# A change to a kernel

A Trainium2 kernel in Tile for eight cores. Each change is traced through the code before it is run; then its result is given, and at the end why.

## The inputs

From the reference program:

~~~python
kernel_name = 'mk_decoder_preln_d1_seqx_r4_8e9115'
~~~

The reference program's inputs, by name, type and shape, before any split over the cores:

~~~text
x: bfloat16 [2, 1024, 256]
ctx_1024: bfloat16 [2, 77, 256]
L0_attn_Wc_down: bfloat16 [256, 128]
L0_attn_Wq_up: bfloat16 [128, 256]
L0_attn_Wkv_up: bfloat16 [128, 32]
L0_attn_Wc_proj: bfloat16 [256, 256]
L0_xattn_W_qkv: bfloat16 [256, 768]
L0_xattn_b_qkv: bfloat16 [768]
L0_xattn_W_out: bfloat16 [256, 256]
L0_xattn_b_out: bfloat16 [256]
L0_ffn_gate_w: bfloat16 [14, 256]
L0_ffn_w1: bfloat16 [14, 256, 512]
L0_ffn_b1: bfloat16 [14, 512]
L0_ffn_w2: bfloat16 [14, 512, 256]
L0_ffn_b2: bfloat16 [14, 256]
~~~

## The kernel

This version passes the check below. Parts that the changes do not touch are left out, as marked.

~~~python
import numpy as np
import ml_dtypes
import concourse.bass as bass
from concourse import mybir
from concourse.dve_ops import TENSOR_ADD_SAT
BF = mybir.dt.bfloat16
F32 = mybir.dt.float32
U16 = mybir.dt.uint16
AF = mybir.ActivationFunctionType
OP = mybir.AluOpType
AX = mybir.AxisListType
I32 = mybir.dt.int32
F16 = mybir.dt.float16
ET = mybir.EngineType
BIG = 3.0e38
RZ_MIN, RZ_MAX = 1.0e-28, 1.0e28
class Plan:
    HOP = {"pe": 0.2, "act": 0.15, "dve": 0.14, "pool": 0.14, "ext": 0.0}
    def __init__(self, free, slots):
        self.ops, self.wr, self.rd = [], {}, {}
        self.free, self.slots, self.floor = dict(free), slots, 0.0
    def ext(self, key, t):
        self.add("ext", 0.0, None, (), (key,), at=t)
    def add(self, eng, dur, fn, r, w, b=0.0, at=0.0, slots=True, nb=0.0):
        o = dict(eng=eng, dur=dur, fn=fn, b=b, nb=nb, at=max(at, self.floor if eng != "ext" else 0.0), i=len(self.ops), pre={}, suc=[], ps=[])
        for k in list(r) + list(w):
# ... lines 27 to 44 left out
        ops = self.ops
# ... lines 46 to 110 left out
def input_shard_spec():
    return {"x": ("core_a", None, None), "ctx_1024": ("core_a", None, None)}
def kernel(tc, ins, outs):
# ... lines 114 to 127 left out
    ):
        def c(shape, dt, name):
            return cst.tile(shape, dt, name=name)
        SB_ = [po.tile([128, 1024], F32, name=f"S{i}") for i in range(2)]
        MB_ = [po.tile([128, 512], F32, name=f"M{i}") for i in range(2)]
        rot = {"s": 0, "m": 0}
        def smt():
            rot["s"] += 1
            return SB_[rot["s"] % 2]
        def misc():
            rot["m"] += 1
            return MB_[rot["m"] % 2]
        def w_(shape, dt, name):
            return wk.tile(shape, dt, name=name, tag=name)
        with tc.manual_schedule():
# ... lines 143 to 179 left out
            V = c([128, 8, 17], BF, "V")
# ... lines 181 to 185 left out
            PT = {}
# ... lines 187 to 231 left out
            KT = c([128, 8, 128], BF, "KT")
# ... lines 233 to 238 left out
            wkv = c([128, 2, 32], BF, "wkv")
            bT = c([128, 60], F32, "bT")
            ctxT = c([128, 2, 77], BF, "ctxT")
            k2T = c([128, 2, 77], BF, "k2T")
            k2z = c([128, 2, 8, 77], BF, "k2z")
            gT = c([128, 2, 14], F32, "gT")
            gsum = c([128, 1], F32, "gsum")
            gmn = c([128, 1], F32, "gmn")
            gwc = c([128, 256], F32, "gwc")
            x1 = c([128, 2, 256], F32, "x1")
            x2 = c([128, 2, 256], F32, "x2")
            x1b = c([128, 2, 256], F32, "x1b")
            hh = c([128, 2, 256], F32, "hh")
            hb = c([128, 2, 256], F32, "hb")
            xnb = c([128, 2, 256], BF, "xnb")
            rzs = c([128, 4, 16], F32, "rzs")
            OH = c([128, 2, 2, 14], BF, "OH")
            GT = c([128, 2, 2, 14], BF, "GT")
            fi = c([128, 2, 2], F32, "fi")
            wts = c([128, 2, 2], F32, "wts")
            mine = c([128, 2, 256], BF, "mine")
            O = [po.tile([128, 512], F32, name=f"O{t}") for t in range(2)]
            P = O[0][:, 384:440]
            pl = Plan({"act": 2.7, "pool": 2.6, "dve": 0.8, "pe": 0.4}, {"S:": 2, "M:": 2, "N:": 1})
            A = pl.add
            where = {}
            def bank(k):
                return {"S": SB_, "M": MB_, "N": O[1:]}[k[0]][where[k]]
            def bfv(k, n):
                return bank(k)[:].bitcast(BF)[:, 0:n * 128].rearrange("p (a b) -> p a b", b=128)
            def ev(eng, dst, src, r, w, n, b=0.0):
                if eng == "act":
                    A("act", n / 1200 + 0.051, lambda: nc.scalar.copy(dst, src()), r, w, b)
                else:
                    A("dve", n / 960 + 0.065, lambda: nc.vector.tensor_copy(dst, src()), r, w, b)
            def ix(i):
                return i if i < 2 else (i - 6 if i >= 8 else i + 2)
# ... lines 276 to 279 left out
            def f():
                for k in range(2):
                    nc.tensor.transpose(bfv("M:wt", 2)[:, k, :], wcd[:, k, :], ident[:])
# ... lines 283 to 287 left out
            def f():
                for k in range(2):
                    nc.tensor.matmul(bank("S:wq")[:, k * 512:k * 512 + 256], wcTc[:, k * 128:(k + 1) * 128], wqu[:], start=True, stop=True)
            A("pe", 0.43, f, ["wcTc", "wqu"], ["S:wq"])
            def f():
                for k in range(2):
                    nc.tensor.matmul(bank("S:wq")[:, 256 + k * 512:288 + k * 512], wcTc[:, k * 128:(k + 1) * 128], wkvu[:], start=True, stop=True)
# ... lines 295 to 298 left out
            def stats(i, key):
                src = xt[:, i, :] if i < 8 else xo[:, i - 8, :]
                A("dve", 0.335, lambda: nc.vector.bn_stats(stx[:, ix(i), :], src), [key], [f"st{i}"])
                A("dve", 0.075, lambda: nc.vector.bn_aggr(mvx[:, ix(i), :], stx[:, ix(i), :]), [f"st{i}"], [f"mv{i}"])
            def rstds(ids, b=0.0):
                lo, hi = min(map(ix, ids)), max(map(ix, ids)) + 1
                ks = [f"mv{i}" for i in ids]
                A("act", 0.19, lambda: nc.scalar.activation(lnx[:, lo:hi], mvx[:, lo:hi, 1], AF.Ln, bias=eps[:]), ks + ["eps"],
                  [f"ln{i}" for i in ids], b)
                A("act", 0.1, lambda: nc.scalar.activation(rsx[:, lo:hi], lnx[:, lo:hi], AF.Exp, scale=-0.5), [f"ln{i}" for i in ids],
                  [f"rs{i}" for i in ids], b)
            def ktrans(j0, n, xkey, eng, b=0.0, pk="M:"):
                for j in range(j0, j0 + n, 2):
                    def f(j=j):
                        for jj in range(2):
                            for k in range(2):
                                nc.tensor.transpose(bfv(f"{pk}x{j}", 4)[:, k * 2 + jj, :], xt[:, j + jj, k * 128:(k + 1) * 128], ident[:])
                    A("pe", 0.4 if j < 4 else 0.27, f, [xkey, "ident"], [f"{pk}x{j}"], b)
                    ev(eng, xT[:, :, j * 128:(j + 2) * 128], lambda j=j: bfv(f"{pk}x{j}", 4).rearrange("p (k a) b -> p k (a b)", k=2),
                       [f"{pk}x{j}"], [f"xT{j}"], 256 if eng == "dve" else 512, b)
            def kproj(j0, n, eng, b=0.0):
                def f():
                    for jj in range(n):
                        for k in range(2):
                            nc.tensor.matmul(bank(f"M:k{j0}")[:, jj * 32:jj * 32 + 32], xT[:, k, (j0 + jj) * 128:(j0 + jj + 1) * 128],
                                             wkv[:, k, :], start=(k == 0), stop=(k == 1))
# ... lines 325 to 339 left out
            def krept(j0, n, eng, b=0.0):
                def f():
                    for jj in range(n):
                        nc.tensor.transpose(bfv(f"M:t{j0}", n)[:, jj, :], Krep[:, j0 + jj].rearrange("p g d -> p (g d)"), ident[:])
                A("pe", 0.1 * n, f, [f"Kr{j}" for j in range(j0, j0 + n)] + ["ident"], [f"M:t{j0}"], b)
                ev(eng, KT[:, j0:j0 + n, :], lambda: bfv(f"M:t{j0}", n), [f"M:t{j0}"], [f"KT{j}" for j in range(j0, j0 + n)],
                   128 * n // (2 if eng == "dve" else 1), b)
            xoT = [c([128, 2, 128], BF, f"xoT{t}") for t in range(2)]
            qn = [c([128, 256], BF, f"qn{t}") for t in range(2)]
            qT = [c([128, 2, 128], BF, f"qT{t}") for t in range(2)]
            def tr2(key, src, r, dst, w, eng, b=0.0):
                def f():
                    for k in range(2):
                        nc.tensor.transpose(bfv(key, 2)[:, k, :], src[:, k * 128:(k + 1) * 128], ident[:])
                A("pe", 0.15, f, r + ["ident"], [key], b)
                ev(eng, dst, lambda: bfv(key, 2), [key], w, 128 if eng == "dve" else 256, b)
            def queries(t, e1, e2, e3, b=0.0):
                qk = "M:" if t == 0 else "N:"
                tr2(f"N:xo{t}", xo[:, t, :], ["xo"], xoT[t][:], [f"xoT{t}"], e1, b)
                def f():
                    for k in range(2):
                        nc.tensor.matmul(bank(f"{qk}q{t}")[:, 0:256], xoT[t][:, k, :], wqc[:, k, :], start=(k == 0), stop=(k == 1))
# ... lines 362 to 402 left out
            NK = ["N:xo0", "N:qt0", "N:xo1", "N:q1", "N:qt1"]
            def attn(t, bb):
                def A(eng, dur, fn, r, w, b=0.0, slots=True):
                    pl.add(eng, dur, fn, r, w, slots=slots, b=bb)
                A("pe", 0.15, lambda: nc.tensor.matmul(O[t][:, 0:272], zer[:, 0:128], zer[:, 0:272], start=True, stop=False,
                                                       skip_group_check=True), ["zer"], [f"O{t}"] + (NK if t else []), slots=False)
                for j in range(4 * t + 4):
                    d = j - 4 * t
                    lo = max(0, 32 * d)
                    w = 128 - lo
                    st = {128: 256, 96: 256, 64: 128, 32: 64}[w]
                    n = min(8, 1024 // st)
                    name = f"d{d}" if d >= 0 else "ab"[j % 2]
                    for g0 in range(0, 8, n):
                        sk = f"S:a{t}.{j}.{g0}"
                        pk = [f"PT{name}.{g}" for g in range(g0, g0 + n, 4)]
                        def f(j=j, lo=lo, w=w, st=st, n=n, g0=g0, sk=sk):
                            Sv = bank(sk)[:, 0:n * st].rearrange("p (g s) -> p g s", g=n)[:, :, 0:2 * w]
                            for q in range(n):
                                nc.tensor.matmul(Sv[:, q, :], KT[:, j, :], qz[t][:, g0 + q, :, lo:128], start=True, stop=True)
                        A("pe", n * 2 * w / 1950 + 0.02, f, [f"KT{j}"] + [f"qz{t}.{g}" for g in range(g0, g0 + n, 2)], [sk])
                        def f(j=j, lo=lo, w=w, st=st, n=n, g0=g0, sk=sk):
                            Sv = bank(sk)[:, 0:n * st].rearrange("p (g s) -> p g s", g=n)[:, :, 0:2 * w]
                            dst = PT[t, j][:].rearrange("p (c g) w -> p g c w", c=2)[:, g0:g0 + n, :, lo:128]
                            nc.scalar.activation(dst, Sv.rearrange("p g (c w) -> p g c w", c=2), AF.Exp)
                        A("act", n * 2 * w / 1200 + 0.051, f, [sk], pk)
                        if d >= 0:
                            def f(j=j, lo=lo, n=n, g0=g0):
                                strip = PT[t, j][:].rearrange("p (c g) w -> p g c w", c=2)[:, g0:g0 + n, :, lo:lo + 32]
                                nc.vector.tensor_tensor(
                                    strip, strip, cmask[:].unsqueeze(1).unsqueeze(1).to_broadcast([128, n, 2, 32]), op=OP.min)
                            A("dve", n * 32 / 960 + 0.065, f, pk + ["cmask"], pk)
                        def f(j=j, n=n, g0=g0):
                            for g in range(g0, g0 + n):
                                for h in (g, 8 + g):
                                    nc.tensor.matmul(O[t][:, h * 17:(h + 1) * 17], PT[t, j][:, h, :], V[:, j, :],
                                                     start=False, stop=(j == 4 * t + 3), skip_group_check=True)
                        A("pe", n * 2 * 0.026, f, pk + [f"V{j}"] + ([f"Pz{d}"] if d > 0 else []) + [f"O{t}"], [f"O{t}"])
            def xprep(A):
                def f():
                    mb = bank("M:cx")[:].bitcast(BF)
                    nc.tensor.transpose(mb[:, 0:128], brow[:], ident[:])
                    for k in range(2):
                        nc.tensor.transpose(mb[:, 128 + k * 128:128 + k * 128 + 77], ctxs[0:77, k * 128:(k + 1) * 128],
                                            ident[0:77, 0:77])
                A("pe", 0.2, f, ["brow", "ctxs", "ident"], ["M:cx"])
                A("dve", 0.127, lambda: nc.vector.tensor_copy(bT[:], bank("M:cx")[:].bitcast(BF)[:, 0:60]), ["M:cx"], ["bT"])
                A("dve", 0.145, lambda: nc.vector.tensor_copy(
                    ctxT[:], bank("M:cx")[:].bitcast(BF)[:, 128:384].rearrange("p (k b) -> p k b", k=2)[:, :, 0:77]), ["M:cx"], ["ctxT"])
                def f():
                    for cc in range(2):
                        for k in range(2):
                            nc.tensor.matmul(bank("M:xk")[:, cc * 77:(cc + 1) * 77], wqkv[:, k, 256 + cc * 128:256 + (cc + 1) * 128],
                                             ctxT[:, k, :], start=(k == 0), stop=(k == 1))
                A("pe", 0.2, f, ["ctxT", "wqkv"], ["M:xk"])
                for cc in range(2):
                    A("dve", 0.205, lambda cc=cc: nc.vector.tensor_scalar(
                        k2T[:, cc, :], bank("M:xk")[:, cc * 77:(cc + 1) * 77], bT[:, 58 + cc:59 + cc], None, op0=OP.add),
                      ["M:xk", "bT"], [f"k2T{cc}"])
                    A("pool", 1.3, lambda cc=cc: nc.gpsimd.tensor_tensor(
                        k2z[:, cc], k2T[:, cc, :].unsqueeze(1).to_broadcast([128, 8, 77]), gm[:, :, 0:77], op=OP.mult),
                      [f"k2T{cc}"] + [f"gm{g}" for g in range(8)], [f"k2z{cc}"])
                def f():
                    for k in range(2):
                        nc.tensor.matmul(bank("M:xv")[0:77, 0:256], ctxT[:, k, :], wqkv[:, k, 512:768], start=(k == 0), stop=(k == 1))
                A("pe", 0.25, f, ["ctxT", "wqkv"], ["M:xv"])
                A("pool", 0.07, lambda: nc.gpsimd.memset(V2[:, :, 16:17], 1.0), [], ["v2o"])
                A("dve", 0.335, lambda: nc.vector.tensor_tensor(
                    V2[0:77, :, 0:16], bank("M:xv")[0:77, 0:256].rearrange("p (h d) -> p h d", h=16),
                    bvb[0:77].rearrange("p (h d) -> p h d", h=16), op=OP.add), ["M:xv", "bvb", "v2o"], ["V2"])
                A("pool", 0.23, lambda: nc.gpsimd.tensor_copy(identf[:], ident[:]), ["ident"], ["identf"])
                A("dve", 0.335, lambda: nc.vector.reduce_sum(gsum[:], gw[:], axis=AX.X), ["gw"], ["gsum"])
                A("dve", 0.07, lambda: nc.vector.tensor_scalar(gmn[:], gsum[:], 1.0 / 256, None, op0=OP.mult), ["gsum"], ["gmn"])
                A("dve", 0.263, lambda: nc.vector.tensor_scalar(gwc[:], gw[:], gmn[:], None, op0=OP.subtract), ["gw", "gmn"], ["gwc"])
                def f():
                    for k in range(2):
                        nc.tensor.transpose(bank("M:gt")[:, k * 128:(k + 1) * 128], gwc[:, k * 128:(k + 1) * 128], identf[:])
                A("pe", 0.4, f, ["gwc", "identf"], ["M:gt"])
                A("dve", 0.094, lambda: nc.vector.tensor_copy(
                    gT[:], bank("M:gt")[:, 0:256].rearrange("p (k b) -> p k b", k=2)[:, :, 0:14]), ["M:gt"], ["gT"])
                A("pool", 0.09, lambda: nc.gpsimd.iota(iota[:], pattern=[[1, 14]], base=0, channel_multiplier=0,
                                                       allow_small_or_imprecise_dtypes=True), [], ["iota"])
                A("pool", 0.135, lambda: nc.gpsimd.memset(tri[:], 1.0), [], ["tri0"])
                A("pool", 0.24, lambda: nc.gpsimd.affine_select(
                    tri[:], tri[:], pattern=[[1, 128]], compare_op=OP.is_gt, fill=0.0, base=0, channel_multiplier=-1), ["tri0"], ["tri"])
                A("pool", 0.5, lambda: nc.gpsimd.iota(iota5[:], pattern=[[1, 512]], base=0, channel_multiplier=0,
                                                      allow_small_or_imprecise_dtypes=True), [], ["iota5"], -5)
                A("pool", 0.455, lambda: nc.gpsimd.memset(xg[:, :, 512:768], 0.0), [], ["xgz"], -5)
                for i in range(2):
                    A("pool", 0.455, lambda i=i: nc.gpsimd.memset(ye[i][:], 0.0), [], [f"yez{i}"], -5)
            memo = {}
            def chain(t, e1, b, A=A, bank=bank, exact=False):
                sk = "S:" if t else "M:"
                def T_(name, shape, dt):
                    if (name, t) not in memo:
                        memo[name, t] = c(shape, dt, f"{name}_{t}")
                    return memo[name, t]
                def bfv(k, n):
                    return bank(k)[:].bitcast(BF)[:, 0:n * 128].rearrange("p (a b) -> p a b", b=128)
                def ev(eng, dst, src, r, w, n, b=0.0):
                    f = nc.scalar.copy if eng == "act" else nc.vector.tensor_copy
                    A(eng, n / 1200 + 0.051 if eng == "act" else n / 960 + 0.065, lambda: f(dst, src()), r, w, b)
                def tr2(key, src, r, dst, w, eng, b=0.0):
                    def f():
                        for k in range(2):
                            nc.tensor.transpose(bfv(key, 2)[:, k, :], src[:, k * 128:(k + 1) * 128], ident[:])
                    A("pe", 0.15, f, r + ["ident"], [key], b)
                    ev(eng, dst, lambda: bfv(key, 2), [key], w, 128 if eng == "dve" else 256, b)
                def k(name):
                    return f"{name}.{t}"
                def normalize(src, skey, idx, tag):
                    rz = rzs[:, idx, :]
                    y = T_("y" + tag, [128, 16, 16], BF)
                    v = lambda: src().rearrange("p (h d) -> p h d", h=16)
                    A("dve", 0.165, lambda: nc.vector.reciprocal(rz, v()[:, :, 16]), [skey], [k("rz" + tag)], b)
                    A("dve", 0.335, lambda: nc.vector.tensor_tensor(y[:], v()[:, :, 0:16], rz.unsqueeze(2).to_broadcast([128, 16, 16]),
                                                                    op=OP.mult), [skey, k("rz" + tag)], [k("y" + tag)], b)
                    yT = T_("yT" + tag, [128, 2, 128], BF)
                    tr2(k("M:yt" + tag), y[:].rearrange("p h d -> p (h d)"), [k("y" + tag)], yT[:], [k("yT" + tag)], e1, b)
                    return yT
                def bn2(src, r, tag):
                    st = T_("st" + tag, [128, 6], F32)
                    mv = T_("mv" + tag, [128, 2], F32)
                    rr = T_("rr" + tag, [128, 2], F32)
                    A("dve", 0.335, lambda: nc.vector.bn_stats(st[:], src), r, [k("st" + tag)], b)
                    A("dve", 0.075, lambda: nc.vector.bn_aggr(mv[:], st[:]), [k("st" + tag)], [k("mv" + tag)], b)
                    A("act", 0.19, lambda: nc.scalar.activation(rr[:, 1:2], mv[:, 1:2], AF.Ln, bias=eps[:]), [k("mv" + tag)], [k("l" + tag)], b)
                    A("act", 0.1, lambda: nc.scalar.activation(rr[:, 0:1], rr[:, 1:2], AF.Exp, scale=-0.5), [k("l" + tag)], [k("r" + tag)], b)
                    return mv, rr
                yT = normalize(lambda: O[t][:, 0:272], f"O{t}", t, "a")
                def f():
                    for kk in range(2):
                        nc.tensor.matmul(bank(k(sk + "pr"))[:, 0:256], yT[:, kk, :], wcp[:, kk, :], start=(kk == 0), stop=(kk == 1))
                A("pe", 0.27, f, [k("yTa"), "wcp"], [k(sk + "pr")], b)
                A("dve", 0.335, lambda: nc.vector.tensor_tensor(x1[:, t], bank(k(sk + "pr"))[:, 0:256], xo[:, t], op=OP.add),
                  [k(sk + "pr"), "xo"], [k("x1")], b)
                A("pool", 0.62, lambda: nc.gpsimd.tensor_tensor(x1b[:, t], x1[:, t], bob[:], op=OP.add), [k("x1"), "bob"], [k("x1b")], b)
                mv1, r1 = bn2(x1[:, t], [k("x1")], "a")
                xn = T_("xn", [128, 256], BF)
                A("dve", 0.33, lambda: nc.vector.tensor_scalar(xn[:], x1[:, t], mv1[:, 0:1], r1[:, 0:1], op0=OP.subtract, op1=OP.mult),
                  [k("x1"), k("mva"), k("ra")], [k("xn")], b)
                xT2 = T_("xT2", [128, 2, 128], BF)
                tr2(k("M:xt"), xn, [k("xn")], xT2[:], [k("xT2")], e1, b)
                q2 = T_("q2", [128, 2, 128], BF)
                def f():
                    for cc in range(2):
                        for kk in range(2):
                            nc.tensor.matmul(bank(k(sk + "q2"))[:, cc * 128:(cc + 1) * 128], wqkv[:, kk, cc * 128:(cc + 1) * 128],
                                             xT2[:, kk, :], start=(kk == 0), stop=(kk == 1))
                A("pe", 0.27, f, [k("xT2"), "wqkv"], [k(sk + "q2")], b)
                for cc in range(2):
                    if cc == 1 and e1 == "act":
                        A("act", 0.25, lambda cc=cc: nc.scalar.activation(
                            q2[:, cc, :], bank(k(sk + "q2"))[:, cc * 128:(cc + 1) * 128], AF.Identity, bias=bT[:, 56 + cc:57 + cc]),
                          [k(sk + "q2"), "bT"], [k(f"q2{cc}")], b)
                    else:
                        A("dve", 0.26, lambda cc=cc: nc.vector.tensor_scalar(
                            q2[:, cc, :], bank(k(sk + "q2"))[:, cc * 128:(cc + 1) * 128], bT[:, 56 + cc:57 + cc], None, op0=OP.add),
                          [k(sk + "q2"), "bT"], [k(f"q2{cc}")], b)
                P2 = T_("P2", [128, 16, 128], BF)
                if exact:
                    for cc in range(2):
                        S = SB_[0]
                        for g in range(8):
                            nc.tensor.matmul(S[:, g * 128:g * 128 + 77], q2[:, cc, :], k2z[:, cc, g, :], start=True, stop=True)
                        sv = S[:].rearrange("p (g w) -> p g w", g=8)[:, :, 0:77]
                        nc.vector.reduce_max(fm[:], sv, axis=AX.X)
                        d = fsm[:, 0:616].rearrange("p (g w) -> p g w", g=8)
                        nc.vector.tensor_tensor(d, sv, fm[:].unsqueeze(2).to_broadcast([128, 8, 77]), op=OP.subtract)
                        nc.scalar.activation(fp[:, 0:616], fsm[:, 0:616], AF.Exp)
                        tb = SB_[1][:].bitcast(BF)[:, 0:1024].rearrange("p (g w) -> p g w", g=8)
                        for g in range(8):
                            nc.tensor.transpose(tb[0:77, g, :], fp[:, g * 77:(g + 1) * 77], ident[:])
                        nc.vector.tensor_copy(P2[0:77, cc * 8:(cc + 1) * 8, :], tb[0:77])
                        for h in range(8 * cc, 8 * cc + 8):
                            nc.tensor.matmul(O[t][:, h * 17:(h + 1) * 17], P2[0:77, h, :], V2[0:77, h, :], start=True, stop=True)
                for cc in range(0 if exact else 2):
                    def f(cc=cc):
                        for g in range(8):
                            nc.tensor.matmul(bank(k(f"S:x{cc}"))[0:77, g * 128:(g + 1) * 128], k2z[:, cc, g, :], q2[:, cc, :],
                                             start=True, stop=True)
                    A("pe", 0.55, f, [k(f"q2{cc}"), f"k2z{cc}"], [k(f"S:x{cc}")], b)
                    A("act", 0.905, lambda cc=cc: nc.scalar.activation(
                        P2[0:77, cc * 8:(cc + 1) * 8, :], bank(k(f"S:x{cc}"))[0:77, :].rearrange("p (g w) -> p g w", g=8), AF.Exp),
                      [k(f"S:x{cc}")], [k(f"P2{cc}")], b)
                    def f(cc=cc):
                        for h in range(8 * cc, 8 * cc + 8):
                            nc.tensor.matmul(O[t][:, h * 17:(h + 1) * 17], P2[0:77, h, :], V2[0:77, h, :], start=True, stop=True)
                    A("pe", 0.22, f, [k(f"P2{cc}"), "V2"], [f"O{t}"], b)
                yT2 = normalize(lambda: O[t][:, 0:272], f"O{t}", 2 + t, "b")
                def f():
                    for kk in range(2):
                        nc.tensor.matmul(bank(k(sk + "ow"))[:, 0:256], yT2[:, kk, :], wout[:, kk, :], start=(kk == 0), stop=(kk == 1))
                A("pe", 0.27, f, [k("yTb"), "wout"], [k(sk + "ow")], b)
                A("dve", 0.335, lambda: nc.vector.tensor_tensor(x2[:, t], bank(k(sk + "ow"))[:, 0:256], x1b[:, t], op=OP.add),
                  [k(sk + "ow"), k("x1b")], [k("x2")], b)
                x2T = T_("x2T", [128, 256], F32)
                def f():
                    for kk in range(2):
                        nc.tensor.transpose(bank(k("M:x2"))[:, kk * 128:(kk + 1) * 128], x2[:, t, kk * 128:(kk + 1) * 128], identf[:])
                A("pe", 0.5, f, [k("x2"), "identf"], [k("M:x2")], b)
                ev(e1, x2T[:], lambda: bank(k("M:x2"))[:, 0:256], [k("M:x2")], [k("x2T")], 256, b)
                mv2, r2 = bn2(x2[:, t], [k("x2")], "b")
                lg = T_("lg", [128, 14], F32)
                def f():
                    for kk in range(2):
                        nc.tensor.matmul(bank(k(sk + "lg"))[:, 0:14], x2T[:, kk * 128:(kk + 1) * 128], gT[:, kk, :], start=(kk == 0), stop=(kk == 1))
                A("pe", 0.15, f, [k("x2T"), "gT"], [k(sk + "lg")], b)
                A("dve", 0.08, lambda: nc.vector.tensor_copy(lg[:], bank(k(sk + "lg"))[:, 0:14]), [k(sk + "lg")], [k("lg")], b)
                m8 = T_("m8", [128, 8], F32)
                i8 = T_("i8", [128, 8], U16)
                A("dve", 0.08, lambda: nc.vector.max(m8[:], lg[:]), [k("lg")], [k("m8")], b)
                A("dve", 0.08, lambda: nc.vector.max_index(i8[:], m8[:], lg[:]), [k("lg"), k("m8")], [k("i8")], b)
                A("dve", 0.07, lambda: nc.vector.tensor_copy(fi[:, t, :], i8[:, 0:2]), [k("i8")], [k("fi")], b)
                io = iota[:].unsqueeze(1).to_broadcast([128, 2, 14])
# ... lines 618 to 620 left out
                def f():
                    if t == 0:
                        nc.tensor.matmul(P[:, 0:56], zer[:, 0:128], zer[:, 0:56], start=True, stop=False, skip_group_check=True)
                    for kk in range(2):
                        nc.tensor.matmul(P[:, 14 * t:14 * t + 14], tri[:], OH[:, t, kk, :], start=False, stop=False, skip_group_check=True)
                        nc.tensor.matmul(P[:, 42:56], ones[:, 0:128], OH[:, t, kk, :], start=False, stop=(t == 1), skip_group_check=True)
                        if t == 0:
                            nc.tensor.matmul(P[:, 14:28], ones[:, 0:128], OH[:, t, kk, :], start=False, stop=False, skip_group_check=True)
                        nc.tensor.matmul(P[:, 0:42], ones[:, 0:128], GT[:, t, kk, :].unsqueeze(1).to_broadcast([128, 3, 14]),
                                         start=False, stop=(t == 1), skip_group_check=True)
                A("pe", 0.25, f, [k("OH"), k("GT"), "tri", "ones", "zer", "O0"], ["P"], b)
                A("dve", 0.33, lambda: nc.vector.tensor_scalar(xnb[:, t], x2[:, t], mv2[:, 0:1], r2[:, 0:1], op0=OP.subtract, op1=OP.mult),
                  [k("x2"), k("mvb"), k("rb")], [k("xnb")], b)
                A("pool", 0.62, lambda: nc.gpsimd.tensor_scalar(hh[:, t], x2[:, t], mv2[:, 0:1], r2[:, 0:1], op0=OP.subtract, op1=OP.mult),
                  [k("x2"), k("mvb"), k("rb")], [k("hh")], b - 2)
                nm = T_("nm", [128, 1], F32)
                A("dve", 0.07, lambda: nc.vector.tensor_scalar(nm[:], m8[:, 0:1], r2[:, 0:1], -1.0, op0=OP.mult, op1=OP.mult),
                  [k("m8"), k("rb")], [k("nm")], b - 2)
                ee = T_("ee", [128, 14], F32)
                zz = T_("zz", [128, 1], F32)
                e2 = T_("e2", [128, 2], F32)
                s2 = T_("s2", [128, 1], F32)
                A("act", 0.3, lambda: nc.scalar.activation(ee[:], lg[:], AF.Exp, bias=nm[:], scale=r2[:, 0:1], accum_out=zz[:]),
                  [k("lg"), k("nm"), k("rb")], [k("zz")], b - 2)
                A("act", 0.3, lambda: nc.scalar.activation(e2[:], m8[:, 0:2], AF.Exp, bias=nm[:], scale=r2[:, 0:1], accum_out=s2[:]),
                  [k("m8"), k("nm"), k("rb")], [k("e2")], b - 2)
                dn = T_("dn", [128, 1], F32)
                rd = T_("rd", [128, 1], F32)
                A("dve", 0.1, lambda: nc.vector.tensor_scalar(dn[:], zz[:], 1e-10, s2[:], op0=OP.mult, op1=OP.max), [k("zz"), k("e2")],
                  [k("dn")], b - 2)
                A("dve", 0.07, lambda: nc.vector.reciprocal(rd[:], dn[:]), [k("dn")], [k("rd")], b - 2)
                A("dve", 0.07, lambda: nc.vector.tensor_scalar(wts[:, t, :], e2[:], rd[:], None, op0=OP.mult), [k("e2"), k("rd")],
                  [k("wts")], b - 2)
            attn(0, 16.0)
            pl.floor = 12.0
            xprep(lambda eng, dur, fn, r, w, b=0.0: A(eng, dur, fn, r, w, nb=9.0 + b))
            pl.floor = 13.5
            ktrans(4, 4, "xt4", "dve")
            for j in range(4, 8):
                stats(j, "xt4")
            rstds([4, 5, 6, 7])
            kproj(4, 4, "pool")
            krept(4, 4, "dve")
            pl.floor = 0.0
            chain(0, "dve", 0.0, A=lambda eng, dur, fn, r, w, b=0.0: A(eng, dur, fn, r, w, nb=16.0 + b))
            attn(1, 0.0)
            chain(1, "act", 0.0, A=lambda eng, dur, fn, r, w, b=0.0: A(eng, dur, fn, r, w, nb=30.0 + b))
            okf = c([128, 64], F32, "okf")
            okb = c([128, 64], BF, "okb")
            flag = c([1, 1], I32, "flag")
            rzv = rzs[:].rearrange("p a h -> p (a h)")
            A("dve", 0.13, lambda: nc.vector.tensor_scalar(okf[:], rzv, RZ_MIN, None, op0=OP.is_ge),
              [f"rz{a}.{t}" for a in "ab" for t in range(2)], ["okf"])
            A("dve", 0.13, lambda: nc.vector.scalar_tensor_tensor(okb[:], rzv, RZ_MAX, okf[:], op0=OP.is_le, op1=OP.mult), ["okf"], ["okb"])
            A("pe", 0.05, lambda: nc.tensor.matmul(bank("M:ok")[0:1, 0:64], ones[:, 0:1], okb[:], start=True, stop=True), ["okb", "ones"], ["M:ok"])
            A("dve", 0.13, lambda: nc.vector.tensor_reduce(flag[:], bank("M:ok")[0:1, 0:64], axis=AX.X, op=OP.min), ["M:ok"], ["flag"])
            order, where = pl.order()
# ... lines 678 to 691 left out
            OF = [c([128, 16, 17], F32, f"OF{t}") for t in range(2)]
            with tc.If(fl[0] < 128, preferred_fallthrough_block=False):
# ... lines 694 to 697 left out
                for t in range(2):
# ... lines 699 to 717 left out
                    def bank2(k):
                        if k not in seen:
                            n = sum(q[0] == k[0] for q in seen)
                            seen[k] = (SB_ if k[0] == "S" else MB_)[n % 2]
                        return seen[k]
                    chain(t, "dve", 0.0, A=lambda eng, dur, fn, r, w, b=0.0: fn(), bank=bank2, exact=True)
            def run(g, n=None):
                k = 0
                for _ in g:
                    k += 1
                    if n is not None and k >= n:
                        return True
                return False
            cn = c([1, 2, 14], I32, "cn")
            nc.vector.tensor_scalar(cn[:, 0, :], P[0:1, 42:56], 1.0, None, op0=OP.max)
            prod = c([128, 2, 2, 14], F32, "prod")
            nc.vector.tensor_tensor(prod[:], OH[:], P[:, 0:28].rearrange("p (t e) -> p t e", t=2).unsqueeze(2).to_broadcast([128, 2, 2, 14]), op=OP.mult)
            nc.vector.tensor_copy(cn[:, 1, :], P[0:1, 28:42])
            sl = c([128, 4], F32, "sl")
            nc.vector.reduce_sum(sl[:], prod[:].rearrange("p t c e -> p (t c) e"), axis=AX.X)
            Sm = c([128, 4, 512], BF, "Sm")
            Ss = c([128, 2, 512], BF, "Ss")
            for q in range(4):
                nc.vector.tensor_scalar(Sm[:, q, :], iota5[:], sl[:, q:q + 1], None, op0=OP.is_equal)
                if q % 2:
                    nc.vector.tensor_tensor(Ss[:, q // 2, :], Sm[:, q - 1, :], Sm[:, q, :], op=OP.add)
            why = "a core has 256 tokens, so a count is at most 256 and an offset at most 512"
            def load(eng_t, row, e0, e1, mx):
                _, v = nc.values_load_multi_w_load_instructions(
                    cn[:, row, e0:e1], engines=[eng_t], min_val=1 - row, max_val=mx, skip_runtime_bounds_check_because=why)
                return list(v)
            peN = [nc.tensor.shape_register(i) for i in range(14)]
            peB = [nc.tensor.shape_register(14 + i) for i in range(14)]
            acH = [nc.scalar.shape_register(i) for i in range(14)]
            acY = [nc.scalar.shape_register(14 + i) for i in range(14)]
            NP, NA, FD = [], [], []
            def regs_pe(e0, e1):
                NP.extend(load(ET.PE, 0, e0, e1, 256))
                for e in range(e0, e1):
                    nc.tensor.move_shape([peN[e], peB[e]], [[(1, NP[e])], [(0, NP[e])]])
            def regs_act(e0, e1):
                NA.extend(load(ET.Activation, 0, e0, e1, 256))
                for e in range(e0, e1):
                    nc.scalar.move_shape([acH[e], acY[e]], [[(1, NA[e]), (256, 4)], [(1, NA[e]), (256, 2)]])
            def regs_dve(e0, e1):
                FD.extend(load(ET.DVE, 1, e0, e1, 512))
            xgp = smt()
            for t in range(2):
# ... lines 766 to 773 left out
            YB_ = O
            def st0(e):
                nc.vector.tensor_copy(xe[e % 4][:], xg[:, :, bass.ds(FD[e], 256)])
            def st1(e):
                S = smt()
# ... lines 779 to 787 left out
            def st2(e):
                mv_ = YB_[e % 2][:].rearrange("p (c n) -> p c n", c=2)
                for dc in range(2):
                    o = mv_[:, dc, :].shape_from_register(peN[e])
                    for fc in range(4):
                        nc.tensor.matmul(o, w2[:, e, fc, dc * 128:(dc + 1) * 128], hT[e % 2][:, fc, :].shape_from_register(peN[e]),
                                         start=(fc == 0), stop=(fc == 3))
                nc.scalar.activation(ye[e % 2][:].shape_from_register(acY[e]), mv_.shape_from_register(acY[e]), AF.Copy)
            def st3(e):
                nc.vector.tensor_copy(yT_[:, :, bass.ds(FD[e], 256)], ye[e % 2][:])
            G = c([128, 2, 512], BF, "G")
# ... lines 799 to 803 left out
            def side():
                for t in range(2):
                    nc.vector.tensor_scalar(Ga[:, t], Sm[:, 2 * t], wts[:, t, 0:1], None, op0=OP.mult)
                    nc.vector.scalar_tensor_tensor(G[:, t], Sm[:, 2 * t + 1], wts[:, t, 1:2], Ga[:, t], op0=OP.mult, op1=OP.add)
                    yield
                    m = misc()
                    mb = m[:].bitcast(BF)[:, 0:512].rearrange("p (c b) -> p c b", c=4)
                    for q in range(4):
                        nc.tensor.transpose(mb[:, q, :], G[:, t, q * 128:(q + 1) * 128], ident[:])
                    nc.vector.tensor_copy(GTs[:, t], mb)
                    yield
                nc.gpsimd.memset(wgb[:], 0.0)
                nc.gpsimd.tensor_tensor(wpr[:], OH[:], wts[:].unsqueeze(3).to_broadcast([128, 2, 2, 14]), op=OP.mult)
                nc.gpsimd.tensor_tensor(wgb[:, :, 0:14], wpr[:, :, 0], wpr[:, :, 1], op=OP.add)
                yield
                m = misc()
                mb = m[:].bitcast(BF)[:, 0:256].rearrange("p (c b) -> p c b", c=2)
                for t in range(2):
                    nc.tensor.transpose(mb[:, t, :], wgb[:, t, :], ident[:])
                nc.vector.tensor_copy(wTs[:], mb)
                yield
                for t in range(2):
                    m = misc()[:, 0:256]
                    nc.tensor.matmul(m[:], wTs[:, t, :], b2[:], start=True, stop=True)
                    nc.vector.tensor_tensor(hb[:, t], m[:], hh[:, t], op=OP.add)
                    yield
            sd = side()
            st0(0)
            st0(1)
            st0(2)
            st1(0)
            regs_dve(4, 8)
            regs_act(4, 8)
# ... lines 837 to 857 left out
            S = smt()
# ... lines 859 to 877 left out
        ev = every[:].rearrange("p (b i) (t d) -> p b i t d", b=2, t=2)
# ... lines 879 to 883 left out
~~~

## The check

Each version is built for the chip and then run in the instruction-level simulator with its race detector on. The run must end, and the outputs must be finite and agree with the reference within bounds. A version can fail by a data race, a semaphore race, a deadlock, NaN or inf, wrong values, a read of memory that it has not written, or a refusal by the build. The simulator fills memory that was never written with NaN and refuses most reads of bytes that still belong to an earlier tile. Tile gives a tile its slot at its first write; tiles of one tag take their slots in the order in which the code first writes them, while other ready work may be reordered; a deadlock over slots is found when the kernel is built. The race detector takes semaphore waits and drains, with what follows from them, as order. Queue order serves between TensorE's matmuls and transposes, except in the row-tile case below; on another engine it does not order a compute instruction's write after an earlier compute instruction's read, whatever the distance. It also counts as data races, when nothing orders them, two engines on one PSUM bank and 32-partition quadrant, reads included; two matmuls from different row tiles of one tiling mode into one bank and quadrant; and two Pool instructions in which different Q7 cores both read or both write the same 16 partitions, the cores being counted from each operand's start partition. A wait on an engine's compute instruction covers its earlier compute instructions. Most reads of SBUF or PSUM bytes last written under another tensor's name are refused, padding included.

## Change 1, to the kernel above

~~~diff
--- before.py
+++ after.py
@@ -242,10 +242,12 @@
             k2T = c([128, 2, 77], BF, "k2T")
             k2z = c([128, 2, 8, 77], BF, "k2z")
             gT = c([128, 2, 14], F32, "gT")
+            gTb = c([128, 2, 2, 14], BF, "gTb")
+            woT = c([128, 4, 128], BF, "woT")
+            Wg = c([128, 2, 2, 14], BF, "Wg")
             gsum = c([128, 1], F32, "gsum")
             gmn = c([128, 1], F32, "gmn")
             gwc = c([128, 256], F32, "gwc")
-            x1 = c([128, 2, 256], F32, "x1")
             x2 = c([128, 2, 256], F32, "x2")
             x1b = c([128, 2, 256], F32, "x1b")
             hh = c([128, 2, 256], F32, "hh")
@@ -480,6 +482,23 @@
                 A("pe", 0.4, f, ["gwc", "identf"], ["M:gt"])
                 A("dve", 0.094, lambda: nc.vector.tensor_copy(
                     gT[:], bank("M:gt")[:, 0:256].rearrange("p (k b) -> p k b", k=2)[:, :, 0:14]), ["M:gt"], ["gT"])
+                def f():
+                    for kk in range(2):
+                        for cc in range(2):
+                            nc.tensor.transpose(bfv("M:wo", 4)[:, 2 * cc + kk, :], wout[:, kk, cc * 128:(cc + 1) * 128], ident[:])
+                A("pe", 0.3, f, ["wout", "ident"], ["M:wo"])
+                A("dve", 0.33, lambda: nc.vector.tensor_copy(woT[:], bfv("M:wo", 4)), ["M:wo"], ["woT"])
+                A("pool", 0.1, lambda: nc.gpsimd.tensor_copy(gTb[:, 0], gT[:]), ["gT"], ["gTh"])
+                A("pool", 0.1, lambda: nc.gpsimd.tensor_tensor(gTb[:, 1], gT[:], gTb[:, 0], op=OP.subtract), ["gT", "gTh"], ["gTl"])
+                def f():
+                    for kk in range(2):
+                        for n, (cc, a) in enumerate([(0, 0), (0, 1), (1, 0), (1, 1)]):
+                            nc.tensor.matmul(bank("M:wg")[:, kk * 14:kk * 14 + 14], woT[:, 2 * cc + kk, :], gTb[:, a, cc, :],
+                                             start=(n == 0), stop=(n == 3))
+                A("pe", 0.25, f, ["woT", "gTh", "gTl"], ["M:wg"])
+                wgv = lambda: bank("M:wg")[:, 0:28].rearrange("p (k e) -> p k e", k=2)
+                A("dve", 0.1, lambda: nc.vector.tensor_copy(Wg[:, 0], wgv()), ["M:wg"], ["Wgh"])
+                A("dve", 0.1, lambda: nc.vector.tensor_tensor(Wg[:, 1], wgv(), Wg[:, 0], op=OP.subtract), ["M:wg", "Wgh"], ["Wg"])
                 A("pool", 0.09, lambda: nc.gpsimd.iota(iota[:], pattern=[[1, 14]], base=0, channel_multiplier=0,
                                                        allow_small_or_imprecise_dtypes=True), [], ["iota"])
                 A("pool", 0.135, lambda: nc.gpsimd.memset(tri[:], 1.0), [], ["tri0"])
@@ -492,7 +511,7 @@
                     A("pool", 0.455, lambda i=i: nc.gpsimd.memset(ye[i][:], 0.0), [], [f"yez{i}"], -5)
             memo = {}
             def chain(t, e1, b, A=A, bank=bank, exact=False):
-                sk = "S:" if t else "M:"
+                sk, qs = ("S:", 512) if t else ("M:", 128)
                 def T_(name, shape, dt):
                     if (name, t) not in memo:
                         memo[name, t] = c(shape, dt, f"{name}_{t}")
@@ -524,7 +543,7 @@
                     st = T_("st" + tag, [128, 6], F32)
                     mv = T_("mv" + tag, [128, 2], F32)
                     rr = T_("rr" + tag, [128, 2], F32)
-                    A("dve", 0.335, lambda: nc.vector.bn_stats(st[:], src), r, [k("st" + tag)], b)
+                    A("dve", 0.335, lambda: nc.vector.bn_stats(st[:], src()), r, [k("st" + tag)], b)
                     A("dve", 0.075, lambda: nc.vector.bn_aggr(mv[:], st[:]), [k("st" + tag)], [k("mv" + tag)], b)
                     A("act", 0.19, lambda: nc.scalar.activation(rr[:, 1:2], mv[:, 1:2], AF.Ln, bias=eps[:]), [k("mv" + tag)], [k("l" + tag)], b)
                     A("act", 0.1, lambda: nc.scalar.activation(rr[:, 0:1], rr[:, 1:2], AF.Exp, scale=-0.5), [k("l" + tag)], [k("r" + tag)], b)
@@ -532,32 +551,34 @@
                 yT = normalize(lambda: O[t][:, 0:272], f"O{t}", t, "a")
                 def f():
                     for kk in range(2):
-                        nc.tensor.matmul(bank(k(sk + "pr"))[:, 0:256], yT[:, kk, :], wcp[:, kk, :], start=(kk == 0), stop=(kk == 1))
+                        nc.tensor.matmul(bank(k(sk + "pr"))[:, 0:256], yT[:, kk, :], wcp[:, kk, :], start=False, stop=(kk == 1),
+                                         skip_group_check=True)
+                A("pe", 0.12, lambda: nc.tensor.matmul(bank(k(sk + "pr"))[:, 0:256], ident[:], xo[:, t], start=True, stop=False,
+                                                       skip_group_check=True), ["xo", "ident", k("ya")], [k(sk + "pr")], b)
                 A("pe", 0.27, f, [k("yTa"), "wcp"], [k(sk + "pr")], b)
-                A("dve", 0.335, lambda: nc.vector.tensor_tensor(x1[:, t], bank(k(sk + "pr"))[:, 0:256], xo[:, t], op=OP.add),
-                  [k(sk + "pr"), "xo"], [k("x1")], b)
-                A("pool", 0.62, lambda: nc.gpsimd.tensor_tensor(x1b[:, t], x1[:, t], bob[:], op=OP.add), [k("x1"), "bob"], [k("x1b")], b)
-                mv1, r1 = bn2(x1[:, t], [k("x1")], "a")
+                x1p = lambda: bank(k(sk + "pr"))[:, 0:256]
+                mv1, r1 = bn2(x1p, [k(sk + "pr")], "a")
                 xn = T_("xn", [128, 256], BF)
-                A("dve", 0.33, lambda: nc.vector.tensor_scalar(xn[:], x1[:, t], mv1[:, 0:1], r1[:, 0:1], op0=OP.subtract, op1=OP.mult),
-                  [k("x1"), k("mva"), k("ra")], [k("xn")], b)
+                A("dve", 0.33, lambda: nc.vector.tensor_scalar(xn[:], x1p(), mv1[:, 0:1], r1[:, 0:1], op0=OP.subtract, op1=OP.mult),
+                  [k(sk + "pr"), k("mva"), k("ra")], [k("xn")], b)
+                A("dve", 0.335, lambda: nc.vector.tensor_tensor(x1b[:, t], x1p(), bob[:], op=OP.add), [k(sk + "pr"), "bob"], [k("x1b")], b)
                 xT2 = T_("xT2", [128, 2, 128], BF)
                 tr2(k("M:xt"), xn, [k("xn")], xT2[:], [k("xT2")], e1, b)
                 q2 = T_("q2", [128, 2, 128], BF)
                 def f():
                     for cc in range(2):
                         for kk in range(2):
-                            nc.tensor.matmul(bank(k(sk + "q2"))[:, cc * 128:(cc + 1) * 128], wqkv[:, kk, cc * 128:(cc + 1) * 128],
+                            nc.tensor.matmul(bank(k(sk + "q2"))[:, cc * qs:cc * qs + 128], wqkv[:, kk, cc * 128:(cc + 1) * 128],
                                              xT2[:, kk, :], start=(kk == 0), stop=(kk == 1))
                 A("pe", 0.27, f, [k("xT2"), "wqkv"], [k(sk + "q2")], b)
                 for cc in range(2):
-                    if cc == 1 and e1 == "act":
+                    if cc == 1 and t == 1:
                         A("act", 0.25, lambda cc=cc: nc.scalar.activation(
-                            q2[:, cc, :], bank(k(sk + "q2"))[:, cc * 128:(cc + 1) * 128], AF.Identity, bias=bT[:, 56 + cc:57 + cc]),
+                            q2[:, cc, :], bank(k(sk + "q2"))[:, cc * qs:cc * qs + 128], AF.Identity, bias=bT[:, 56 + cc:57 + cc]),
                           [k(sk + "q2"), "bT"], [k(f"q2{cc}")], b)
                     else:
                         A("dve", 0.26, lambda cc=cc: nc.vector.tensor_scalar(
-                            q2[:, cc, :], bank(k(sk + "q2"))[:, cc * 128:(cc + 1) * 128], bT[:, 56 + cc:57 + cc], None, op0=OP.add),
+                            q2[:, cc, :], bank(k(sk + "q2"))[:, cc * qs:cc * qs + 128], bT[:, 56 + cc:57 + cc], None, op0=OP.add),
                           [k(sk + "q2"), "bT"], [k(f"q2{cc}")], b)
                 P2 = T_("P2", [128, 16, 128], BF)
                 if exact:
@@ -577,18 +598,22 @@
                         for h in range(8 * cc, 8 * cc + 8):
                             nc.tensor.matmul(O[t][:, h * 17:(h + 1) * 17], P2[0:77, h, :], V2[0:77, h, :], start=True, stop=True)
                 for cc in range(0 if exact else 2):
-                    def f(cc=cc):
-                        for g in range(8):
-                            nc.tensor.matmul(bank(k(f"S:x{cc}"))[0:77, g * 128:(g + 1) * 128], k2z[:, cc, g, :], q2[:, cc, :],
-                                             start=True, stop=True)
-                    A("pe", 0.55, f, [k(f"q2{cc}"), f"k2z{cc}"], [k(f"S:x{cc}")], b)
-                    A("act", 0.905, lambda cc=cc: nc.scalar.activation(
-                        P2[0:77, cc * 8:(cc + 1) * 8, :], bank(k(f"S:x{cc}"))[0:77, :].rearrange("p (g w) -> p g w", g=8), AF.Exp),
-                      [k(f"S:x{cc}")], [k(f"P2{cc}")], b)
-                    def f(cc=cc):
-                        for h in range(8 * cc, 8 * cc + 8):
-                            nc.tensor.matmul(O[t][:, h * 17:(h + 1) * 17], P2[0:77, h, :], V2[0:77, h, :], start=True, stop=True)
-                    A("pe", 0.22, f, [k(f"P2{cc}"), "V2"], [f"O{t}"], b)
+                    xk = k(f"S:x{cc}")
+                    for q in range(2):
+                        def f(xk=xk, cc=cc, q=q):
+                            for g in range(4 * q, 4 * q + 4):
+                                nc.tensor.matmul(bank(xk)[0:77, g * 128:(g + 1) * 128], k2z[:, cc, g, :], q2[:, cc, :],
+                                                 start=True, stop=True)
+                        A("pe", 0.28, f, [k(f"q2{cc}"), f"k2z{cc}"] + [xk] * q, [k(f"xs{cc}{q}") if q else xk], b)
+                    for q in range(2):
+                        A("act", 0.478, lambda xk=xk, cc=cc, q=q: nc.scalar.activation(
+                            P2[0:77, cc * 8 + 4 * q:cc * 8 + 4 * q + 4, :],
+                            bank(xk)[0:77, q * 512:(q + 1) * 512].rearrange("p (g w) -> p g w", g=4), AF.Exp),
+                          [xk] + [k(f"xs{cc}{q}")] * q, [k(f"P2{cc}{q}")], b)
+                        def f(cc=cc, q=q):
+                            for h in range(8 * cc + 4 * q, 8 * cc + 4 * q + 4):
+                                nc.tensor.matmul(O[t][:, h * 17:(h + 1) * 17], P2[0:77, h, :], V2[0:77, h, :], start=True, stop=True)
+                        A("pe", 0.11, f, [k(f"P2{cc}{q}"), "V2"], [f"O{t}"], b)
                 yT2 = normalize(lambda: O[t][:, 0:272], f"O{t}", 2 + t, "b")
                 def f():
                     for kk in range(2):
@@ -596,19 +621,27 @@
                 A("pe", 0.27, f, [k("yTb"), "wout"], [k(sk + "ow")], b)
                 A("dve", 0.335, lambda: nc.vector.tensor_tensor(x2[:, t], bank(k(sk + "ow"))[:, 0:256], x1b[:, t], op=OP.add),
                   [k(sk + "ow"), k("x1b")], [k("x2")], b)
-                x2T = T_("x2T", [128, 256], F32)
+                x1T = T_("x1T", [128, 256], F32)
+                lg1 = T_("lg1", [128, 14], F32)
+                lg = T_("lg", [128, 14], F32)
                 def f():
                     for kk in range(2):
-                        nc.tensor.transpose(bank(k("M:x2"))[:, kk * 128:(kk + 1) * 128], x2[:, t, kk * 128:(kk + 1) * 128], identf[:])
-                A("pe", 0.5, f, [k("x2"), "identf"], [k("M:x2")], b)
-                ev(e1, x2T[:], lambda: bank(k("M:x2"))[:, 0:256], [k("M:x2")], [k("x2T")], 256, b)
-                mv2, r2 = bn2(x2[:, t], [k("x2")], "b")
-                lg = T_("lg", [128, 14], F32)
+                        nc.tensor.transpose(bank(k("M:x1"))[:, kk * 128:(kk + 1) * 128], x1b[:, t, kk * 128:(kk + 1) * 128], identf[:])
+                A("pe", 0.3, f, [k("x1b"), "identf"], [k("M:x1")], b)
+                ev("dve", x1T[:], lambda: bank(k("M:x1"))[:, 0:256], [k("M:x1")], [k("x1T")], 256, b)
                 def f():
                     for kk in range(2):
-                        nc.tensor.matmul(bank(k(sk + "lg"))[:, 0:14], x2T[:, kk * 128:(kk + 1) * 128], gT[:, kk, :], start=(kk == 0), stop=(kk == 1))
-                A("pe", 0.15, f, [k("x2T"), "gT"], [k(sk + "lg")], b)
-                A("dve", 0.08, lambda: nc.vector.tensor_copy(lg[:], bank(k(sk + "lg"))[:, 0:14]), [k(sk + "lg")], [k("lg")], b)
+                        nc.tensor.matmul(bank(k("M:l1"))[:, 0:14], x1T[:, kk * 128:(kk + 1) * 128], gT[:, kk, :], start=(kk == 0), stop=(kk == 1))
+                A("pe", 0.15, f, [k("x1T"), "gT"], [k("M:l1")], b)
+                A("dve", 0.08, lambda: nc.vector.tensor_copy(lg1[:], bank(k("M:l1"))[:, 0:14]), [k("M:l1")], [k("lg1")], b)
+                def f():
+                    for kk in range(2):
+                        for a in range(2):
+                            nc.tensor.matmul(bank(k("M:lg"))[:, 0:14], yT2[:, kk, :], Wg[:, a, kk, :], start=(kk + a == 0), stop=(kk + a == 2))
+                A("pe", 0.1, f, [k("yTb"), "Wg"], [k("M:lg")], b)
+                A("dve", 0.08, lambda: nc.vector.tensor_tensor(lg[:], bank(k("M:lg"))[:, 0:14], lg1[:], op=OP.add),
+                  [k("M:lg"), k("lg1")], [k("lg")], b)
+                mv2, r2 = bn2(lambda: x2[:, t], [k("x2")], "b")
                 m8 = T_("m8", [128, 8], F32)
                 i8 = T_("i8", [128, 8], U16)
                 A("dve", 0.08, lambda: nc.vector.max(m8[:], lg[:]), [k("lg")], [k("m8")], b)
@@ -633,24 +666,21 @@
                   [k("x2"), k("mvb"), k("rb")], [k("xnb")], b)
                 A("pool", 0.62, lambda: nc.gpsimd.tensor_scalar(hh[:, t], x2[:, t], mv2[:, 0:1], r2[:, 0:1], op0=OP.subtract, op1=OP.mult),
                   [k("x2"), k("mvb"), k("rb")], [k("hh")], b - 2)
-                nm = T_("nm", [128, 1], F32)
-                A("dve", 0.07, lambda: nc.vector.tensor_scalar(nm[:], m8[:, 0:1], r2[:, 0:1], -1.0, op0=OP.mult, op1=OP.mult),
-                  [k("m8"), k("rb")], [k("nm")], b - 2)
-                ee = T_("ee", [128, 14], F32)
-                zz = T_("zz", [128, 1], F32)
-                e2 = T_("e2", [128, 2], F32)
-                s2 = T_("s2", [128, 1], F32)
-                A("act", 0.3, lambda: nc.scalar.activation(ee[:], lg[:], AF.Exp, bias=nm[:], scale=r2[:, 0:1], accum_out=zz[:]),
-                  [k("lg"), k("nm"), k("rb")], [k("zz")], b - 2)
-                A("act", 0.3, lambda: nc.scalar.activation(e2[:], m8[:, 0:2], AF.Exp, bias=nm[:], scale=r2[:, 0:1], accum_out=s2[:]),
-                  [k("m8"), k("nm"), k("rb")], [k("e2")], b - 2)
-                dn = T_("dn", [128, 1], F32)
-                rd = T_("rd", [128, 1], F32)
-                A("dve", 0.1, lambda: nc.vector.tensor_scalar(dn[:], zz[:], 1e-10, s2[:], op0=OP.mult, op1=OP.max), [k("zz"), k("e2")],
-                  [k("dn")], b - 2)
-                A("dve", 0.07, lambda: nc.vector.reciprocal(rd[:], dn[:]), [k("dn")], [k("rd")], b - 2)
-                A("dve", 0.07, lambda: nc.vector.tensor_scalar(wts[:, t, :], e2[:], rd[:], None, op0=OP.mult), [k("e2"), k("rd")],
-                  [k("wts")], b - 2)
+                post[t] = (m8, r2, lg)
+            post = {}
+            def weights(t):
+                m8, r2, lg = post[t]
+                nm = c([128, 1], F32, f"nm{t}")
+                ee = c([128, 14], F32, f"ee{t}")
+                zz = c([128, 1], F32, f"zz{t}")
+                e2 = c([128, 2], F32, f"e2{t}")
+                s2 = c([128, 1], F32, f"s2{t}")
+                dn = c([128, 1], F32, f"dn{t}")
+                nc.gpsimd.tensor_scalar(nm[:], m8[:, 0:1], r2[:, 0:1], -1.0, op0=OP.mult, op1=OP.mult)
+                nc.scalar.activation(ee[:], lg[:], AF.Exp, bias=nm[:], scale=r2[:, 0:1], accum_out=zz[:])
+                nc.scalar.activation(e2[:], m8[:, 0:2], AF.Exp, bias=nm[:], scale=r2[:, 0:1], accum_out=s2[:])
+                nc.gpsimd.tensor_scalar(dn[:], zz[:], 1e-10, s2[:], op0=OP.mult, op1=OP.max)
+                nc.gpsimd.tensor_scalar(wts[:, t, :], e2[:], dn[:], None, op0=OP.divide)
             attn(0, 16.0)
             pl.floor = 12.0
             xprep(lambda eng, dur, fn, r, w, b=0.0: A(eng, dur, fn, r, w, nb=9.0 + b))
@@ -741,6 +771,9 @@
                 nc.vector.tensor_scalar(Sm[:, q, :], iota5[:], sl[:, q:q + 1], None, op0=OP.is_equal)
                 if q % 2:
                     nc.vector.tensor_tensor(Ss[:, q // 2, :], Sm[:, q - 1, :], Sm[:, q, :], op=OP.add)
+            for t in range(2):
+                weights(t)
+            nc.scalar.preload_act_table_set("gelu_and_others")
             why = "a core has 256 tokens, so a count is at most 256 and an offset at most 512"
             def load(eng_t, row, e0, e1, mx):
                 _, v = nc.values_load_multi_w_load_instructions(
~~~

### Trace

1. The hunks, in order.
   - Tiles: `gTb`, `woT` and `Wg` are added, and `x1` (2048 bytes per partition) goes.
   - `xprep`: transposes of `wout` into `M:wo`, hi/lo halves `gTb`, product `M:wg`, hi/lo halves `Wg`.
   - `chain` head: `qs` is 512 for t=1 and 128 for t=0. `bn2` now takes a callable.
   - Projection: an identity matmul adds `xo` inside PSUM. `x1p` reads the bank. `x1b` moves from Pool to DVE.
   - `q2`: column offsets become `cc * qs`, and the ACT branch is chosen by `t == 1`.
   - Cross attention: split into halves `q`.
   - Gate: `lg` becomes `x1b @ gT` plus `yT2 @ Wg`.
   - Weights: the softmax tail moves to `weights(t)` after the `If`, partly on Pool, followed by a table preload.

2. `woT` and `Wg`: are the indices right? The transpose of `wout[:, kk, cc*128:...]` goes to slot `2 * cc + kk`, so slots 0, 1, 2, 3 hold (cc,kk) = (0,0), (0,1), (1,0), (1,1). Each slot has output column d on partitions and input row on the free axis. `bfv("M:wo", 4)` covers 512 of the tile's 1024 bf16 slots. Each 128-wide block is even and aligned, which satisfies the Trainium skill's PSUM page on 2-byte transposes.
   The matmul with `lhsT = woT[:, 2*cc+kk]` and `rhs = gTb[:, a, cc]` sums over d and gives rows of `wout @ g` for block kk. n=0 starts and n=3 stops. For kk=1, columns 14:28 start only after kk=0 has finished its four terms, so the bits cleared by the second start belong to a finished sum. The values are right.

3. Types in that block: `gTb[:, 0]` is [128,2,14], the same shape as `gT`. Pool reads only SBUF there. `Wg` is made on DVE with one PSUM input and one SBUF input, which is legal. Each lo half subtracts its own hi half, keyed `gTh` and `Wgh`. `wgv` is called late, once `where` is bound.

4. Identity add: are both operands usable? `xo[:, t, :]` is transposed with `ident` into a bf16 view, so it is bf16 like `ident`, and the product is exact in fp32. The identity matmul has `start=True`; then kk=0 and kk=1 have `start=False` and accumulate over the same 256 columns. Could another matmul clear the bits in between? `pr` owns its bank under the plan, if a second writer of a slotted key keeps the slot; `add` and `order` are left out in the relevant part. Both operations name `k(sk + "pr")` in `w`, the identity one first, so they share one key.

5. Could holding `pr` early starve the slots? For t=0 `M:pr.0` is taken after `ya` and waits for `yTa`, which needs `M:yta.0`. M has two slots. Other M holders, such as `M:wo`, `M:wg` and `M:k`, drain by themselves, so the second slot comes free. For t=1 `pr` lies in S while `yta` lies in M, so no cycle forms there.
   `M:lg` is held until `lg1`, which needs `M:x1` and then `M:l1`, each drained by one DVE copy. With one slot held by `M:lg`, the other still serves them in turn. `x1b` is also ready long before `yTb`. No pair of printed M keys can both be held waiting for a third, except among `lg.0`, `lg.1` and `pr.0`. `pr.0` is finished before `yTb.0` exists, and `lg.1` comes much later than `lg1.0`. A stall would need an odd order from the unseen scheduler.

6. The exact path calls each function at once with `bank2`. For t=0 from an empty `seen`, the M keys alternate: `yta` MB0, `pr` MB1, `xt` MB0, `q2` MB1, `ytb` MB0, `ow` MB1, `x1` MB0, `l1` MB1, `lg` MB0. All three `x1p` reads (`bn_stats`, `xn`, `x1b`) come before `q2` reuses MB1. `l1` follows the `x2` read of `ow`. `lg` reuses MB0 after `x1T` is copied. For t=1, `pr` and `q2` alternate in S, and `q2` is copied out before `S = SB_[0]` is written. Nothing is overwritten early.

7. `q2` with `qs = 512`: the columns are 0:128 and 512:640 of a 1024-column fp32 tile, so banks one and two of S. DVE reads cc=0 and ACT reads cc=1 in different banks. For t=0 both halves sit in one M bank and both are read by DVE. This removes a shared bank.

8. Cross-attention halves: q=0 covers g 0..3 in columns 0:512, and q=1 covers g 4..7 in 512:1024. The first ACT reads bank one while PE fills bank two. ACT q=0 needs `xk`; ACT q=1 needs `xk` and `xs{cc}1`. PE q=1 lists `xk` as a read, so it follows allocation and keeps the slot busy. `xs` carries no slot prefix. P2 heads are 0..3, 4..7, 8..11 and 12..15, each matched by its `P2{cc}{q}` key. Every O matmul has `start=True, stop=True` on its own 17 columns, so cleared bits do no harm.
   The default arguments `xk`, `cc` and `q` bind in every deferred function.

9. Gate algebra: `x2 = y@wout + x1b`, so `x2@g = x1b@g + y@(wout@g)`. The second group starts at kk+a=0 only and stops at kk+a=2 only, four terms in all. Is precision lost? hi plus lo of bf16 keeps about 16 bits, while `y` is already bf16 in both versions, so the new error is far below the existing one. A near tie between experts could flip, but is not shown to.
   `x1T` replaces `x2T`: fp32 input, `identf`, fp32 output, as before.

10. `P` in the O[0] bank: its matmuls read `OH`, which follows `lg`, `yT2` and so both reads of O[0] in normalize "b". The order survives although `lg` no longer waits for `x2`.

11. `weights(t)`: `m8`, `r2` and `lg` are tiles from `memo`, so the exact path rewrites the same ones and `post` holds them either way. Each new tile is written before it is read: `nm` by Pool, `zz` and `s2` by `accum_out`, `dn` by Pool, then `wts`. All are SBUF, so Pool is allowed. `wts` is first read in `side()`, and `sd = side()` comes later in the text. Tile adds the waits across Pool, ACT, DVE. Division of `e2` by `dn` equals the old reciprocal and multiply; the Trainium skill does not say whether Pool takes `divide`.
   `preload_act_table_set` comes after the last printed Exp, so Exp keeps its table; whether the builder has this call is not visible either.

12. Leftovers: no printed line still reads `x1`, `k("x1")`, `x2T` or `rd`. The `rz` keys that `okf` reads are unchanged. New tiles add about 1.3 KiB against 2 KiB removed, so space does not press.

13. No printed line leads to a fault. The riskiest new access is the long-lived read of `pr` by three DVE operations while the bank rotates. It is closed by `[k(sk + "pr")]` in each read list, and in the exact path by the alternation worked out in step 6. What remains is a builder refusal (Pool divide, preload call) or a slot stall in unseen code. The forecast is a pass.

Verdict before the run: it passes the check (chance of passing: 75 in 100).

### Result

The version was refused by the build.

~~~text
AssertionError: tensor_scalar on nc.gpsimd: op0=divide and op1=bypass must each be one of bypass, add, subtract, mult, max, min, is_equal, is_gt, is_ge, is_le, is_lt, the Pool engine's TENSOR_SCALAR op set (neuron-cc: NCC_IXCG966 "Instruction engine check failed (Pool)"; a bit-vector op pair is a Vector-engine-only form there, NCC_IBIR766). not_equal and the bit-vector ops run on nc.vector.tensor_scalar; divide, pow, mod and abs_max on neither engine's tensor_scalar
~~~

## Trying a fix

Step 11 left open whether Pool takes `divide`, and step 13 listed it as a possible refusal. The message settles it: `op0=divide` in the `wts` line of `weights(t)` is outside Pool's set, and in neither engine's `tensor_scalar`. The repair needs a VectorE `reciprocal` of `dn`, then Pool `mult`.

~~~diff
--- before.py
+++ after.py
@@ -681,5 +681,7 @@
                 nc.scalar.activation(e2[:], m8[:, 0:2], AF.Exp, bias=nm[:], scale=r2[:, 0:1], accum_out=s2[:])
                 nc.gpsimd.tensor_scalar(dn[:], zz[:], 1e-10, s2[:], op0=OP.mult, op1=OP.max)
-                nc.gpsimd.tensor_scalar(wts[:, t, :], e2[:], dn[:], None, op0=OP.divide)
+                rd = c([128, 1], F32, f"rd{t}")
+                nc.vector.reciprocal(rd[:], dn[:])
+                nc.gpsimd.tensor_scalar(wts[:, t, :], e2[:], rd[:], None, op0=OP.mult)
             attn(0, 16.0)
             pl.floor = 12.0
~~~

The remaining printed Pool `tensor_scalar` calls use only `mult`, `max` and `subtract`, all in the listed set. The values return to the old reciprocal and product. Two [128, 1] tiles `rd0` and `rd1` are added, far less than `x1` freed, and Tile orders Pool, VectorE and Pool again through them. The main risk is a second fault hidden by the refusal, such as the table preload or a slot stall in left-out scheduling code. Chance of passing: 77 in 100.

The patched version passed the check.

The pass confirms that the refused operation was the fault. It also shows that the Pool `mult` and `max` lines, the table preload and the slot order of the rest of change 1 hold for this check; the patched version was not run on a chip. The patch cures the fault and gives up only the fused quotient: `weights` now goes from Pool to VectorE and back. No other printed line uses `OP.divide`. The final product did not need to be on Pool: the kernel before the change ran it on VectorE with the same operations.

## Why change 1 failed

The rule comes from the build: each ALU operation of a `tensor_scalar` has to be in the set that its engine accepts, wherever its operands lie. Before the change a VectorE `reciprocal` and a `tensor_scalar` with `op0=OP.mult` kept the division out of `tensor_scalar`. The change folded the two into one instruction and moved it to Pool; moving that instruction back to VectorE alone would not have helped.

On a chip. The build refuses this version, so no program exists and nothing reaches a chip.

The trace in hindsight. Step 11 reached the exact line and said "All are SBUF, so Pool is allowed". That checks the memory of the operands and not the operation. It then left `divide` as an open question, and step 13 carried it as a leftover while forecasting a pass. Step 13's "No printed line leads to a fault" was false, since the divide line is printed and is the fault.

The open question should have weighed far more. The printed code hinted at the answer: the removed lines spelled the quotient as `nc.vector.reciprocal` and `OP.mult`, and every other printed `tensor_scalar` on either engine uses add, subtract, mult, max or a comparison. The full list of Pool operations stands in the message.

Steps 11 and 13 also doubted the `preload_act_table_set` call, and step 13 a slot stall. The patched version keeps the call and the slotted keys as they were and passed, so neither doubt was borne out.

To carry over. When a change moves arithmetic to Pool's `tensor_scalar` or fuses a reciprocal and multiply, check each ALU operation against what that engine's instruction accepts, not only the operand memories. `divide` is accepted by neither Pool's nor VectorE's `tensor_scalar`.
